# A change to a kernel

A Trainium2 kernel in Tile for eight cores. Each change is traced through the code before it is run; then its result is given, and at the end why.

## The inputs

From the reference program:

~~~python
kernel_name = 'mk_xattn_ffn_d1_seqx_r4_3297f5'
~~~

The reference program's inputs, by name, type and shape, before any split over the cores:

~~~text
x: bfloat16 [32, 256, 256]
ctx_1024: bfloat16 [32, 77, 256]
L0_xattn_Wq: bfloat16 [256, 256]
L0_xattn_bq: bfloat16 [256]
L0_xattn_Wk: bfloat16 [256, 256]
L0_xattn_bk: bfloat16 [256]
L0_xattn_Wv: bfloat16 [256, 256]
L0_xattn_bv: bfloat16 [256]
L0_xattn_Wo: bfloat16 [256, 256]
L0_xattn_bo: bfloat16 [256]
L0_ffn_w1_w: bfloat16 [1024, 256]
L0_ffn_w1_s: bfloat16 [1024]
L0_ffn_w2_w: bfloat16 [1024, 256]
L0_ffn_w2_s: bfloat16 [1024]
L0_ffn_h1_w: bfloat16 [1024, 1024]
L0_ffn_h1_s: bfloat16 [1024]
L0_ffn_h2_w: bfloat16 [1024, 1024]
L0_ffn_h2_s: bfloat16 [1024]
L0_ffn_w3_w: bfloat16 [256, 1024]
L0_ffn_w3_s: bfloat16 [256]
~~~

## The kernel

This version passes the check below.

~~~python
from concourse import mybir
import concourse.bass as bass
AF = mybir.ActivationFunctionType
ALU = mybir.AluOpType
BF = mybir.dt.bfloat16
F32 = mybir.dt.float32
AX = mybir.AxisListType
ALL = ("core_a", "core_b", "hbm")
P = 128
NB = 4
TK = 77
H = 8
NEG = -1.0e30
EPS = 1e-5
SCALE = 32.0 ** -0.5
def input_shard_spec():
    return {
        "x": (ALL, None, None),
        "ctx_1024": (ALL, None, None),
        "L0_ffn_w1_w": (ALL, None),
        "L0_ffn_w1_s": (ALL,),
        "L0_ffn_w2_w": (ALL, None),
        "L0_ffn_w2_s": (ALL,),
        "L0_ffn_h1_w": (ALL, None),
        "L0_ffn_h1_s": (ALL,),
        "L0_ffn_h2_w": (ALL, None),
        "L0_ffn_h2_s": (ALL,),
        "L0_ffn_w3_w": (None, ALL),
    }
def kernel(tc, ins, outs):
    nc = tc.nc
    out = outs[0]
    x_in = ins["x"]
    ctx_in = ins["ctx_1024"]
    with (
        tc.sbuf_pool(name="const", bufs=1) as cp,
        tc.sbuf_pool(name="work", bufs=2) as wp,
        tc.psum_pool(name="psf", bufs=4) as psf,
        tc.psum_pool(name="pss", bufs=1) as pss,
        tc.psum_pool(name="pst", bufs=2) as pst,
    ):
        xs = cp.tile([P, NB, 2, 256], BF, name="xs")
        cx = cp.tile([TK, NB, 256], BF, name="cx")
        wn = {}
        nc.sync.dma_start(out=xs[:, 0], in_=x_in[0].rearrange("(t p) d -> p t d", p=P))
        nc.scalar.dma_start(out=cx[:], in_=ctx_in.rearrange("b k d -> k b d"))
        for i, n in enumerate(("Wq", "Wk", "Wv", "Wo")):
            wn[n] = cp.tile([P, 2, 256], BF, name="n_" + n)
            (nc.sync if i % 2 == 0 else nc.scalar).dma_start(
                out=wn[n][:], in_=ins["L0_xattn_" + n].rearrange("(t p) d -> p t d", p=P))
        bq = cp.tile([P, 2], BF, name="bq")
        bk = cp.tile([P, 2], BF, name="bk")
        nc.sync.dma_start(out=bq[:], in_=ins["L0_xattn_bq"].rearrange("(t p) -> p t", p=P))
        nc.scalar.dma_start(out=bk[:], in_=ins["L0_xattn_bk"].rearrange("(t p) -> p t", p=P))
        bv = cp.tile([TK, 256], BF, name="bv")
        bo = cp.tile([P, 256], BF, name="bo")
        nc.gpsimd.dma_start(out=bv[:], in_=ins["L0_xattn_bv"][:].partition_broadcast(TK))
        nc.gpsimd.dma_start(out=bo[:], in_=ins["L0_xattn_bo"][:].partition_broadcast(P))
        wnat = cp.tile([P, 2560], BF, name="wnat")
        w3nat = cp.tile([P, 2, P], BF, name="w3nat")
        sc = cp.tile([P, 6], BF, name="sc")
        offs = {"w1": (0, 256), "w2": (256, 256), "h1": (512, 1024), "h2": (1536, 1024)}
        for i, n in enumerate(("w1", "w2", "h1", "h2")):
            o, w = offs[n]
            e = nc.sync if i % 2 == 0 else nc.scalar
            e.dma_start(out=wnat[:, o:o + w], in_=ins[f"L0_ffn_{n}_w"][:])
            e.dma_start(out=sc[:, i:i + 1], in_=ins[f"L0_ffn_{n}_s"].rearrange("(p o) -> p o", o=1))
        nc.sync.dma_start(out=w3nat[:], in_=ins["L0_ffn_w3_w"].rearrange("(t p) i -> p t i", p=P))
        nc.scalar.dma_start(out=sc[:, 4:6], in_=ins["L0_ffn_w3_s"].rearrange("(t p) -> p t", p=P))
        for b in range(1, NB):
            nc.sync.dma_start(out=xs[:, b], in_=x_in[b].rearrange("(t p) d -> p t d", p=P))
        ident = cp.tile([P, P], BF, name="ident")
        nc.gpsimd.memset(ident[:], 1.0)
        nc.gpsimd.affine_select(out=ident[:], in_=ident[:], pattern=[[-1, P]], compare_op=ALU.is_equal,
                                fill=0.0, base=0, channel_multiplier=1)
        mask = cp.tile([P, TK], F32, name="mask")
        nc.gpsimd.memset(mask[:], 0.0)
        nc.gpsimd.affine_select(out=mask[:], in_=mask[:], pattern=[[-1, TK]], compare_op=ALU.is_ge,
                                fill=NEG, base=0, channel_multiplier=1)
        kblk = cp.tile([P, 2, NB, 4, TK], BF, name="kblk")
        nc.gpsimd.memset(kblk[:], 0.0)
        vext = cp.tile([TK, NB, H, 33], BF, name="vext")
        nc.gpsimd.memset(vext[:, :, :, 32:33], 1.0)
        scf = cp.tile([P, 6], F32, name="scf")
        bqf = cp.tile([P, 2], F32, name="bqf")
        bkf = cp.tile([P, 2], F32, name="bkf")
        nc.vector.tensor_copy(out=bqf[:], in_=bq[:])
        nc.vector.tensor_copy(out=bkf[:], in_=bk[:])
        nc.vector.tensor_copy(out=scf[:], in_=sc[:])
        w12a = cp.tile([P, 8, 4, P], BF, name="w12a")
        h1a = cp.tile([P, 8, 8, P], BF, name="h1a")
        h2a = cp.tile([P, 8, 8, P], BF, name="h2a")
        w3a = cp.tile([P, 8, 256], BF, name="w3a")
        oall = cp.tile([P, 8, NB, 2, 256], BF, name="oall")
        I32 = mybir.dt.int32
        def layernorm(dst, src, n=2):
            st = wp.tile([P, n, 6], F32, name="st", bufs=4)
            mv = wp.tile([P, n, 2], F32, name="mv", bufs=4)
            for t in range(n):
                nc.vector.bn_stats(out=st[:, t], in_=src[:, t])
                nc.vector.bn_aggr(out=mv[:, t], in_=st[:, t])
            v = wp.tile([P, n], F32, name="v", bufs=4)
            s = wp.tile([P, n], I32, name="s", bufs=4)
            y = wp.tile([P, n], I32, name="y", bufs=4)
            a = wp.tile([P, n], F32, name="a", bufs=4)
            yf = y[:].bitcast(F32)
            nc.vector.tensor_scalar(out=v[:], in0=mv[:, :, 1], scalar1=EPS, scalar2=None, op0=ALU.add)
            nc.vector.tensor_scalar(out=s[:], in0=v[:].bitcast(I32), scalar1=1, scalar2=None,
                                    op0=ALU.logical_shift_right)
            nc.vector.tensor_scalar(out=y[:], in0=s[:], scalar1=-1.0, scalar2=1597463007.0,
                                    op0=ALU.mult, op1=ALU.add)
            for _ in range(3):
                nc.vector.scalar_tensor_tensor(out=a[:], in0=yf, scalar=-0.5, in1=yf, op0=ALU.mult, op1=ALU.mult)
                nc.vector.tensor_tensor(out=a[:], in0=a[:], in1=v[:], op=ALU.mult)
                nc.vector.scalar_tensor_tensor(out=yf, in0=a[:], scalar=1.5, in1=yf, op0=ALU.add, op1=ALU.mult)
            for t in range(n):
                nc.vector.tensor_scalar(out=dst[:, t], in0=src[:, t], scalar1=mv[:, t, 0:1], scalar2=yf[:, t:t + 1],
                                        op0=ALU.subtract, op1=ALU.mult)
        def transpose_in(dst, src):
            ps = pst.tile([P, 2, 256], BF, name="pT", tag="t")
            for t in range(2):
                for k in range(2):
                    nc.tensor.transpose(ps[:, k, t * P:(t + 1) * P], src[:, t, k * P:(k + 1) * P], ident[:])
            nc.vector.tensor_copy(out=dst, in_=ps[:])
        wT = {}
        for n in ("Wq", "Wk", "Wv", "Wo"):
            wT[n] = cp.tile([P, 2, 256], BF, name="t_" + n)
            ps = pst.tile([P, 2, 256], BF, name="pT", tag="t")
            for t in range(2):
                for k in range(2):
                    nc.tensor.transpose(ps[:, k, t * P:(t + 1) * P], wn[n][:, t, k * P:(k + 1) * P], ident[:])
            nc.scalar.copy(out=wT[n][:], in_=ps[:])
        cT = cp.tile([P, 2, NB, TK], BF, name="cT")
        pc = pst.tile([P, 2, NB, 80], BF, name="pc", tag="t")
        for b in range(NB):
            for k in range(2):
                nc.tensor.transpose(pc[:, k, b, 0:TK], cx[:, b, k * P:(k + 1) * P], ident[0:TK, 0:TK])
        nc.vector.tensor_copy(out=cT[:], in_=pc[:, :, :, 0:TK])
        for m in range(2):
            pk = pst.tile([P, NB, TK], F32, name="pk", tag="t")
            for k in range(2):
                nc.tensor.matmul(pk[:], wT["Wk"][:, k, m * P:(m + 1) * P], cT[:, k],
                                 start=k == 0, stop=k == 1)
            for j in range(4):
                nc.vector.tensor_scalar(
                    out=kblk[32 * j:32 * j + 32, m, :, j, :], in0=pk[32 * j:32 * j + 32],
                    scalar1=bkf[32 * j:32 * j + 32, m:m + 1], scalar2=None, op0=ALU.add)
        for b in range(NB):
            pv = pst.tile([TK, 256], F32, name="pv", tag="t")
            for k in range(2):
                nc.tensor.matmul(pv[:], cT[:, k, b], wT["Wv"][:, k], start=k == 0, stop=k == 1)
            nc.vector.tensor_tensor(
                out=vext[:, b, :, 0:32], in0=pv[:].rearrange("p (h d) -> p h d", d=32),
                in1=bv[:].rearrange("p (h d) -> p h d", d=32), op=ALU.add)
        x1s = {}
        xT1s = {}
        def attention(b):
            xb = wp.tile([P, 2, 256], F32, name="xb")
            for t in range(2):
                nc.gpsimd.tensor_tensor(out=xb[:, t], in0=xs[:, b, t], in1=bo[:], op=ALU.add)
            xh = wp.tile([P, 2, 256], BF, name="xh")
            layernorm(xh, xs[:, b])
            xT = wp.tile([P, 2, 256], BF, name="xT")
            transpose_in(xT[:], xh)
            qT = wp.tile([P, 2, 256], BF, name="qT")
            for m in range(2):
                pq = pst.tile([P, 256], F32, name="pq", tag="t")
                for k in range(2):
                    nc.tensor.matmul(pq[:], wT["Wq"][:, k, m * P:(m + 1) * P], xT[:, k], start=k == 0, stop=k == 1)
                nc.vector.tensor_scalar(out=qT[:, m], in0=pq[:], scalar1=bqf[:, m:m + 1], scalar2=None, op0=ALU.add)
            x1 = wp.tile([P, 2, 256], F32, name="x1", bufs=3)
            x1s[b] = x1
            xh1 = wp.tile([P, 2, 256], BF, name="xh1")
            for t in range(2):
                S = pss.tile([P, 2, 512], F32, name="S")
                for m in range(2):
                    nc.tensor.matmul(S[:, m, 0:4 * TK], qT[:, m, t * P:(t + 1) * P],
                                     kblk[:, m, b].rearrange("p j k -> p (j k)"), start=True, stop=True)
                Sv = S[:, :, 0:4 * TK].rearrange("p m (j k) -> p m j k", k=TK)
                if t == 0:
                    mb = mask[:].unsqueeze(1).unsqueeze(1).to_broadcast([P, 2, 4, TK])
                    nc.vector.tensor_tensor(out=Sv, in0=Sv, in1=mb, op=ALU.add)
                mx = wp.tile([P, 2, 4, 1], F32, name="mx")
                nc.vector.tensor_reduce(out=mx[:].rearrange("p m j o -> p m (j o)"), in_=Sv, axis=AX.X, op=ALU.max)
                Sm = wp.tile([P, 2, 4, TK], BF, name="Sm")
                nc.vector.tensor_tensor(out=Sm[:], in0=Sv, in1=mx[:].to_broadcast([P, 2, 4, TK]), op=ALU.subtract)
                Pm = wp.tile([P, H, TK], BF, name="Pm")
                nc.scalar.activation(out=Pm[:].rearrange("p h k -> p (h k)"),
                                     in_=Sm[:].rearrange("p m j k -> p (m j k)"), func=AF.Exp, scale=SCALE)
                pP = pst.tile([TK, H, P], BF, name="pP", tag="t")
                for h in range(H):
                    nc.tensor.transpose(pP[:, h], Pm[:, h], ident[:])
                PT = wp.tile([TK, H, P], BF, name="PT")
                nc.scalar.copy(out=PT[:], in_=pP[:])
                pO = pst.tile([P, H, 33], F32, name="pO", tag="t")
                for h in range(H):
                    nc.tensor.matmul(pO[:, h], PT[:, h], vext[:, b, h], start=True, stop=True)
                rz = wp.tile([P, H, 1], F32, name="rz")
                nc.vector.reciprocal(out=rz[:], in_=pO[:, :, 32:33])
                O = wp.tile([P, H, 32], BF, name="O")
                nc.vector.tensor_tensor(out=O[:], in0=pO[:, :, 0:32], in1=rz[:].to_broadcast([P, H, 32]), op=ALU.mult)
                pOT = pst.tile([P, 2, P], BF, name="pOT", tag="t")
                Of = O[:].rearrange("p h d -> p (h d)")
                for k in range(2):
                    nc.tensor.transpose(pOT[:, k], Of[:, k * P:(k + 1) * P], ident[:])
                OT = wp.tile([P, 2, P], BF, name="OT")
                nc.scalar.copy(out=OT[:], in_=pOT[:])
                py = pst.tile([P, 256], F32, name="py", tag="t")
                for k in range(2):
                    nc.tensor.matmul(py[:], OT[:, k], wT["Wo"][:, k], start=k == 0, stop=k == 1)
                nc.vector.tensor_tensor(out=x1[:, t], in0=py[:], in1=xb[:, t], op=ALU.add)
            layernorm(xh1, x1)
            xT1 = wp.tile([P, 2, 256], BF, name="xT1")
            xT1s[b] = xT1
            transpose_in(xT1[:], xh1)
        def ffn(b, coll, recv):
            xT1 = xT1s[b]
            x1 = x1s[b]
            hT = wp.tile([P, 8, 256], BF, name="hT")
            for mp in range(4):
                p1 = psf.tile([P, 2, 256], F32, name="p1", tag="f")
                p2 = psf.tile([P, 2, 256], F32, name="p2", tag="f")
                for pp, w0 in ((p1, 0), (p2, 2)):
                    for i in range(2):
                        for k in range(2):
                            nc.tensor.matmul(pp[:, i], w12a[:, 2 * mp + i, w0 + k], xT1[:, k], start=k == 0, stop=k == 1)
                sl = wp.tile([P, 2, 256], BF, name="sl")
                nc.scalar.activation(out=sl[:], in_=p1[:], func=AF.Silu)
                nc.vector.tensor_tensor(out=hT[:, 2 * mp:2 * mp + 2], in0=sl[:], in1=p2[:], op=ALU.mult)
            cur = hT
            for nm, wa in (("g1", h1a), ("g2", h2a)):
                g = wp.tile([P, 8, 256], BF, name=nm)
                for mp in range(4):
                    p1 = psf.tile([P, 2, 256], F32, name="p1", tag="f")
                    for i in range(2):
                        for k in range(8):
                            nc.tensor.matmul(p1[:, i], wa[:, 2 * mp + i, k], cur[:, k], start=k == 0, stop=k == 7)
                    nc.scalar.activation(out=g[:, 2 * mp:2 * mp + 2], in_=p1[:], func=AF.Gelu)
                cur = g
            ob = wp.tile([P, 2, 256], BF, name="ob")
            p3 = psf.tile([P, 2, 256], F32, name="p3", tag="f")
            for t in range(2):
                for k in range(8):
                    nc.tensor.matmul(p3[:, t], cur[:, k, t * P:(t + 1) * P], w3a[:, k], start=k == 0, stop=k == 7)
            nc.vector.tensor_tensor(out=ob[:], in0=p3[:], in1=x1[:], op=ALU.add)
            inc = coll.remote_dma_broadcast_einops(oall[:, :, b], ob[:], remote_sem=recv, repeat="R p t f -> S p R t f")
            coll.wait_inc(recv, inc, acquire=[oall[:, :, b]])
            ov = out.rearrange("(r b) (t p) d -> b t p r d", b=NB, p=P)
            for t in range(2):
                (nc.sync if t == 0 else nc.scalar).dma_start(out=ov[b, t], in_=oall[:, :, b, t])
        groups = [list(range(8))]
        with tc.collective(replica_groups=groups, shared_outs=[w12a[:], h1a[:], h2a[:], w3a[:], oall[:]], sems=8) as coll:
            ws = cp.tile([P, 2560], BF, name="ws")
            for i, n in enumerate(("w1", "w2", "h1", "h2")):
                o, w = offs[n]
                nc.vector.tensor_scalar(out=ws[:, o:o + w], in0=wnat[:, o:o + w], scalar1=scf[:, i:i + 1],
                                        scalar2=None, op0=ALU.mult)
            w3s = cp.tile([P, 2, P], BF, name="w3s")
            for t in range(2):
                nc.vector.tensor_scalar(out=w3s[:, t], in0=w3nat[:, t], scalar1=scf[:, 4 + t:5 + t],
                                        scalar2=None, op0=ALU.mult)
            mine = []
            for pi, (o, nblk, dst) in enumerate(((0, 4, w12a), (512, 8, h1a), (1536, 8, h2a))):
                ps = psf.tile([P, nblk, P], BF, name=f"pw{pi}", tag="f")
                for k in range(nblk):
                    nc.tensor.transpose(ps[:, k], ws[:, o + k * P:o + (k + 1) * P], ident[:])
                mt = cp.tile([P, nblk, P], BF, name=f"mine{pi}")
                (nc.vector.tensor_copy if pi % 2 else nc.scalar.copy)(out=mt[:], in_=ps[:])
                inc = coll.remote_dma_broadcast_einops(dst[:], mt[:], remote_sem=coll.sems[pi], repeat="R p k f -> S p R k f")
                mine.append((pi, inc, dst))
            ps = psf.tile([P, 256], BF, name="pw3", tag="f")
            for t in range(2):
                nc.tensor.transpose(ps[:, t * P:(t + 1) * P], w3s[:, t], ident[:])
            mt = cp.tile([P, 256], BF, name="mine3")
            nc.vector.tensor_copy(out=mt[:], in_=ps[:])
            inc = coll.remote_dma_broadcast_einops(w3a[:], mt[:], remote_sem=coll.sems[3], repeat="R p f -> S p R f")
            mine.append((3, inc, w3a))
            for pi, inc, dst in mine:
                coll.wait_inc(coll.sems[pi], inc, acquire=[dst[:]])
            attention(0)
            attention(1)
            ffn(0, coll, coll.sems[4])
            attention(2)
            ffn(1, coll, coll.sems[5])
            attention(3)
            ffn(2, coll, coll.sems[6])
            ffn(3, coll, coll.sems[7])
~~~

## The check

Each version is built for the chip and then run in the instruction-level simulator with its race detector on. The run must end, and the outputs must be finite and agree with the reference within bounds. A version can fail by a data race, a semaphore race, a deadlock, NaN or inf, wrong values, a read of memory that it has not written, or a refusal by the build. The simulator fills memory that was never written with NaN and refuses most reads of bytes that still belong to an earlier tile. Tile gives a tile its slot at its first write; tiles of one tag take their slots in the order in which the code first writes them, while other ready work may be reordered; a deadlock over slots is found when the kernel is built.

## Change 1, to the kernel above

~~~diff
--- before.py
+++ after.py
@@ -4,12 +4,16 @@
 ALU = mybir.AluOpType
 BF = mybir.dt.bfloat16
 F32 = mybir.dt.float32
+I32 = mybir.dt.int32
 AX = mybir.AxisListType
 ALL = ("core_a", "core_b", "hbm")
 P = 128
 NB = 4
 TK = 77
+KM = 64
+KR = TK - KM
 H = 8
+NR = H * KR
 NEG = -1.0e30
 EPS = 1e-5
 SCALE = 32.0 ** -0.5
@@ -27,239 +31,335 @@
         "L0_ffn_h2_s": (ALL,),
         "L0_ffn_w3_w": (None, ALL),
     }
+def _merge(main, side, ratio):
+    acc = 0.0
+    for _ in main:
+        acc += ratio
+        while acc >= 1.0 and side is not None:
+            acc -= 1.0
+            if next(side, "end") == "end":
+                side = None
+    if side is not None:
+        for _ in side:
+            pass
 def kernel(tc, ins, outs):
     nc = tc.nc
     out = outs[0]
     x_in = ins["x"]
     ctx_in = ins["ctx_1024"]
+    NT = 2 * NB
     with (
         tc.sbuf_pool(name="const", bufs=1) as cp,
         tc.sbuf_pool(name="work", bufs=2) as wp,
         tc.psum_pool(name="psf", bufs=4) as psf,
-        tc.psum_pool(name="pss", bufs=1) as pss,
+        tc.psum_pool(name="pss", bufs=2) as pss,
         tc.psum_pool(name="pst", bufs=2) as pst,
     ):
+        nc.scalar.preload_act_table_set("natural_log_exp_and_others")
         xs = cp.tile([P, NB, 2, 256], BF, name="xs")
         cx = cp.tile([TK, NB, 256], BF, name="cx")
-        wn = {}
-        nc.sync.dma_start(out=xs[:, 0], in_=x_in[0].rearrange("(t p) d -> p t d", p=P))
-        nc.scalar.dma_start(out=cx[:], in_=ctx_in.rearrange("b k d -> k b d"))
-        for i, n in enumerate(("Wq", "Wk", "Wv", "Wo")):
-            wn[n] = cp.tile([P, 2, 256], BF, name="n_" + n)
-            (nc.sync if i % 2 == 0 else nc.scalar).dma_start(
-                out=wn[n][:], in_=ins["L0_xattn_" + n].rearrange("(t p) d -> p t d", p=P))
-        bq = cp.tile([P, 2], BF, name="bq")
-        bk = cp.tile([P, 2], BF, name="bk")
-        nc.sync.dma_start(out=bq[:], in_=ins["L0_xattn_bq"].rearrange("(t p) -> p t", p=P))
-        nc.scalar.dma_start(out=bk[:], in_=ins["L0_xattn_bk"].rearrange("(t p) -> p t", p=P))
-        bv = cp.tile([TK, 256], BF, name="bv")
+        wn = {n: cp.tile([P, 2, 256], BF, name="n_" + n) for n in ("Wq", "Wk", "Wv", "Wo")}
+        bias = cp.tile([P, 3, 2], BF, name="bias")
         bo = cp.tile([P, 256], BF, name="bo")
-        nc.gpsimd.dma_start(out=bv[:], in_=ins["L0_xattn_bv"][:].partition_broadcast(TK))
-        nc.gpsimd.dma_start(out=bo[:], in_=ins["L0_xattn_bo"][:].partition_broadcast(P))
+        sc = cp.tile([P, 6], BF, name="sc")
         wnat = cp.tile([P, 2560], BF, name="wnat")
         w3nat = cp.tile([P, 2, P], BF, name="w3nat")
-        sc = cp.tile([P, 6], BF, name="sc")
         offs = {"w1": (0, 256), "w2": (256, 256), "h1": (512, 1024), "h2": (1536, 1024)}
+        def ldx(e, b):
+            e.dma_start(out=xs[:, b], in_=x_in[b].rearrange("(t p) d -> p t d", p=P))
+        def ldw(e, n):
+            e.dma_start(out=wn[n][:], in_=ins["L0_xattn_" + n].rearrange("(t p) d -> p t d", p=P))
+        def ldf(e, n):
+            o, w = offs[n]
+            e.dma_start(out=wnat[:, o:o + w], in_=ins[f"L0_ffn_{n}_w"][:])
+        ldx(nc.sync, 0)
+        ldw(nc.scalar, "Wk")
+        nc.sync.dma_start(out=cx[:], in_=ctx_in.rearrange("b k d -> k b d"))
+        ldw(nc.scalar, "Wq")
+        for i, n in enumerate(("bk", "bq", "bv")):
+            nc.gpsimd.dma_start(out=bias[:, i], in_=ins["L0_xattn_" + n].rearrange("(t p) -> p t", p=P))
+        ldw(nc.sync, "Wv")
+        ldw(nc.scalar, "Wo")
+        ldf(nc.sync, "w1")
+        ldf(nc.scalar, "w2")
         for i, n in enumerate(("w1", "w2", "h1", "h2")):
-            o, w = offs[n]
-            e = nc.sync if i % 2 == 0 else nc.scalar
-            e.dma_start(out=wnat[:, o:o + w], in_=ins[f"L0_ffn_{n}_w"][:])
-            e.dma_start(out=sc[:, i:i + 1], in_=ins[f"L0_ffn_{n}_s"].rearrange("(p o) -> p o", o=1))
+            (nc.sync if i % 2 == 0 else nc.scalar).dma_start(
+                out=sc[:, i:i + 1], in_=ins[f"L0_ffn_{n}_s"].rearrange("(p o) -> p o", o=1))
+        nc.sync.dma_start(out=bo[:], in_=ins["L0_xattn_bo"][:].partition_broadcast(P))
+        ldf(nc.sync, "h1")
+        ldf(nc.scalar, "h2")
         nc.sync.dma_start(out=w3nat[:], in_=ins["L0_ffn_w3_w"].rearrange("(t p) i -> p t i", p=P))
         nc.scalar.dma_start(out=sc[:, 4:6], in_=ins["L0_ffn_w3_s"].rearrange("(t p) -> p t", p=P))
         for b in range(1, NB):
-            nc.sync.dma_start(out=xs[:, b], in_=x_in[b].rearrange("(t p) d -> p t d", p=P))
-        ident = cp.tile([P, P], BF, name="ident")
-        nc.gpsimd.memset(ident[:], 1.0)
-        nc.gpsimd.affine_select(out=ident[:], in_=ident[:], pattern=[[-1, P]], compare_op=ALU.is_equal,
-                                fill=0.0, base=0, channel_multiplier=1)
-        mask = cp.tile([P, TK], F32, name="mask")
-        nc.gpsimd.memset(mask[:], 0.0)
-        nc.gpsimd.affine_select(out=mask[:], in_=mask[:], pattern=[[-1, TK]], compare_op=ALU.is_ge,
-                                fill=NEG, base=0, channel_multiplier=1)
-        kblk = cp.tile([P, 2, NB, 4, TK], BF, name="kblk")
-        nc.gpsimd.memset(kblk[:], 0.0)
-        vext = cp.tile([TK, NB, H, 33], BF, name="vext")
-        nc.gpsimd.memset(vext[:, :, :, 32:33], 1.0)
-        scf = cp.tile([P, 6], F32, name="scf")
-        bqf = cp.tile([P, 2], F32, name="bqf")
-        bkf = cp.tile([P, 2], F32, name="bkf")
-        nc.vector.tensor_copy(out=bqf[:], in_=bq[:])
-        nc.vector.tensor_copy(out=bkf[:], in_=bk[:])
-        nc.vector.tensor_copy(out=scf[:], in_=sc[:])
+            ldx(nc.sync, b)
         w12a = cp.tile([P, 8, 4, P], BF, name="w12a")
         h1a = cp.tile([P, 8, 8, P], BF, name="h1a")
         h2a = cp.tile([P, 8, 8, P], BF, name="h2a")
         w3a = cp.tile([P, 8, 256], BF, name="w3a")
-        oall = cp.tile([P, 8, NB, 2, 256], BF, name="oall")
-        I32 = mybir.dt.int32
-        def layernorm(dst, src, n=2):
-            st = wp.tile([P, n, 6], F32, name="st", bufs=4)
-            mv = wp.tile([P, n, 2], F32, name="mv", bufs=4)
-            for t in range(n):
-                nc.vector.bn_stats(out=st[:, t], in_=src[:, t])
+        oall = cp.tile([P, NT, 8, 256], BF, name="oall")
+        groups = [list(range(8))]
+        TG = [(0,), (1,), (2, 3), (4, 5), (6,), (7,)]
+        coll_cm = tc.collective(replica_groups=groups, shared_outs=[w12a[:], h1a[:], h2a[:], w3a[:], oall[:]],
+                                sems=4 + len(TG))
+        coll = coll_cm.__enter__()
+        ident = cp.tile([P, P], BF, name="ident")
+        nc.vector.memset(ident[:], 1.0)
+        nc.gpsimd.affine_select(out=ident[:], in_=ident[:], pattern=[[-1, P]], compare_op=ALU.is_equal,
+                                fill=0.0, base=0, channel_multiplier=1)
+        kblk = cp.tile([P, 2, NB, 4, TK], BF, name="kblk")
+        nc.vector.memset(kblk[:], 0.0)
+        mask = cp.tile([P, TK], F32, name="mask")
+        nc.vector.memset(mask[:], 0.0)
+        nc.gpsimd.affine_select(out=mask[:], in_=mask[:], pattern=[[-1, TK]], compare_op=ALU.is_ge,
+                                fill=NEG, base=0, channel_multiplier=1)
+        vm = cp.tile([P, NB, 4, 2, 33], BF, name="vm")
+        nc.gpsimd.memset(vm[:], 0.0)
+        nc.gpsimd.memset(vm[0:KM, :, :, 0, 32:33], 1.0)
+        nc.gpsimd.memset(vm[KM:P, :, :, 1, 32:33], 1.0)
+        bm = cp.tile([NR, H, 33], BF, name="bm")
+        nc.gpsimd.memset(bm[:], 1.0)
+        nc.gpsimd.affine_select(out=bm[:], in_=bm[:], pattern=[[-KR, H], [0, 33]], compare_op=ALU.is_ge,
+                                fill=0.0, base=0, channel_multiplier=1)
+        nc.gpsimd.affine_select(out=bm[:], in_=bm[:], pattern=[[KR, H], [0, 33]], compare_op=ALU.is_ge,
+                                fill=0.0, base=KR - 1, channel_multiplier=-1)
+        vr = cp.tile([NR, NB, H, 33], BF, name="vr")
+        for b in range(NB):
+            nc.gpsimd.tensor_copy(out=vr[:, b], in_=bm[:])
+        epst = cp.tile([P, 1], F32, name="epst")
+        nc.vector.memset(epst[:], EPS)
+        biasf = cp.tile([P, 3, 2], F32, name="biasf")
+        nc.vector.tensor_copy(out=biasf[:], in_=bias[:])
+        def ln_stats(srcs, act):
+            n = len(srcs)
+            st = wp.tile([P, 2, 6], F32, name="st", bufs=4)
+            mv = wp.tile([P, 2, 2], F32, name="mv", bufs=4)
+            for t, s_ in enumerate(srcs):
+                nc.vector.bn_stats(out=st[:, t], in_=s_)
                 nc.vector.bn_aggr(out=mv[:, t], in_=st[:, t])
-            v = wp.tile([P, n], F32, name="v", bufs=4)
-            s = wp.tile([P, n], I32, name="s", bufs=4)
-            y = wp.tile([P, n], I32, name="y", bufs=4)
-            a = wp.tile([P, n], F32, name="a", bufs=4)
-            yf = y[:].bitcast(F32)
-            nc.vector.tensor_scalar(out=v[:], in0=mv[:, :, 1], scalar1=EPS, scalar2=None, op0=ALU.add)
-            nc.vector.tensor_scalar(out=s[:], in0=v[:].bitcast(I32), scalar1=1, scalar2=None,
-                                    op0=ALU.logical_shift_right)
-            nc.vector.tensor_scalar(out=y[:], in0=s[:], scalar1=-1.0, scalar2=1597463007.0,
-                                    op0=ALU.mult, op1=ALU.add)
-            for _ in range(3):
-                nc.vector.scalar_tensor_tensor(out=a[:], in0=yf, scalar=-0.5, in1=yf, op0=ALU.mult, op1=ALU.mult)
-                nc.vector.tensor_tensor(out=a[:], in0=a[:], in1=v[:], op=ALU.mult)
-                nc.vector.scalar_tensor_tensor(out=yf, in0=a[:], scalar=1.5, in1=yf, op0=ALU.add, op1=ALU.mult)
-            for t in range(n):
-                nc.vector.tensor_scalar(out=dst[:, t], in0=src[:, t], scalar1=mv[:, t, 0:1], scalar2=yf[:, t:t + 1],
-                                        op0=ALU.subtract, op1=ALU.mult)
-        def transpose_in(dst, src):
-            ps = pst.tile([P, 2, 256], BF, name="pT", tag="t")
-            for t in range(2):
-                for k in range(2):
-                    nc.tensor.transpose(ps[:, k, t * P:(t + 1) * P], src[:, t, k * P:(k + 1) * P], ident[:])
-            nc.vector.tensor_copy(out=dst, in_=ps[:])
-        wT = {}
-        for n in ("Wq", "Wk", "Wv", "Wo"):
-            wT[n] = cp.tile([P, 2, 256], BF, name="t_" + n)
-            ps = pst.tile([P, 2, 256], BF, name="pT", tag="t")
+            y = wp.tile([P, 2], I32, name="y", bufs=4)
+            yf = y[:, 0:n].bitcast(F32)
+            a = wp.tile([P, 2], F32, name="a", bufs=4)[:, 0:n]
+            if act:
+                nc.scalar.activation(out=a, in_=mv[:, 0:n, 1], func=AF.Ln, bias=epst[:])
+                nc.scalar.activation(out=yf, in_=a, func=AF.Exp, scale=-0.5)
+            else:
+                v = wp.tile([P, 2], F32, name="v", bufs=4)[:, 0:n]
+                s = wp.tile([P, 2], I32, name="s", bufs=4)[:, 0:n]
+                nc.vector.tensor_scalar(out=v, in0=mv[:, 0:n, 1], scalar1=EPS, scalar2=None, op0=ALU.add)
+                nc.vector.tensor_scalar(out=s, in0=v.bitcast(I32), scalar1=1, scalar2=None,
+                                        op0=ALU.logical_shift_right)
+                nc.vector.tensor_scalar(out=y[:, 0:n], in0=s, scalar1=-1.0, scalar2=1597463007.0,
+                                        op0=ALU.mult, op1=ALU.add)
+                for _ in range(3):
+                    nc.vector.scalar_tensor_tensor(out=a, in0=yf, scalar=-0.5, in1=yf, op0=ALU.mult, op1=ALU.mult)
+                    nc.vector.tensor_tensor(out=a, in0=a, in1=v, op=ALU.mult)
+                    nc.vector.scalar_tensor_tensor(out=yf, in0=a, scalar=1.5, in1=yf, op0=ALU.add, op1=ALU.mult)
+            return mv, yf
+        def ln_apply(dst, src, mv, yf, t):
+            nc.vector.tensor_scalar(out=dst, in0=src, scalar1=mv[:, t, 0:1], scalar2=yf[:, t:t + 1],
+                                    op0=ALU.subtract, op1=ALU.mult)
+        def transp2(dst, src, eng):
+            ps = pst.tile([P, 2, P], BF, name="pT", tag="t")
+            for k in range(2):
+                nc.tensor.transpose(ps[:, k], src[:, k * P:(k + 1) * P], ident[:])
+            if eng is nc.scalar:
+                nc.scalar.copy(out=dst, in_=ps[:])
+            else:
+                nc.vector.tensor_copy(out=dst, in_=ps[:])
+        wT = {n: cp.tile([P, 2, 256], BF, name="t_" + n) for n in wn}
+        def wtrans(n):
+            ps = psf.tile([P, 2, 256], BF, name="pWT", tag="f")
             for t in range(2):
                 for k in range(2):
                     nc.tensor.transpose(ps[:, k, t * P:(t + 1) * P], wn[n][:, t, k * P:(k + 1) * P], ident[:])
             nc.scalar.copy(out=wT[n][:], in_=ps[:])
         cT = cp.tile([P, 2, NB, TK], BF, name="cT")
-        pc = pst.tile([P, 2, NB, 80], BF, name="pc", tag="t")
-        for b in range(NB):
+        def ctx_T(bs):
+            n = len(bs)
+            pc = psf.tile([P, 2, NB, 80], BF, name="pc", tag="f")
+            for i, b in enumerate(bs):
+                for k in range(2):
+                    nc.tensor.transpose(pc[:, k, i, 0:TK], cx[:, b, k * P:(k + 1) * P], ident[0:TK, 0:TK])
+            nc.vector.tensor_copy(out=cT[:, :, bs[0]:bs[0] + n], in_=pc[:, :, 0:n, 0:TK])
+        def kproj(bs):
+            b0, n = bs[0], len(bs)
+            for m in range(2):
+                pk = psf.tile([P, NB, TK], F32, name="pk", tag="f")
+                for k in range(2):
+                    nc.tensor.matmul(pk[:, 0:n], wT["Wk"][:, k, m * P:(m + 1) * P], cT[:, k, b0:b0 + n],
+                                     start=k == 0, stop=k == 1)
+                for j in range(4):
+                    r = slice(32 * j, 32 * j + 32)
+                    if j % 2:
+                        nc.scalar.activation(out=kblk[r, m, b0:b0 + n, j, :], in_=pk[r, 0:n], func=AF.Identity,
+                                             bias=biasf[r, 0, m:m + 1])
+                    else:
+                        nc.vector.tensor_scalar(out=kblk[r, m, b0:b0 + n, j, :], in0=pk[r, 0:n],
+                                                scalar1=biasf[r, 0, m:m + 1], scalar2=None, op0=ALU.add)
+        def vproj(b):
+            pv = psf.tile([P, 2, 256], F32, name="pv", tag="f")
             for k in range(2):
-                nc.tensor.transpose(pc[:, k, b, 0:TK], cx[:, b, k * P:(k + 1) * P], ident[0:TK, 0:TK])
-        nc.vector.tensor_copy(out=cT[:], in_=pc[:, :, :, 0:TK])
-        for m in range(2):
-            pk = pst.tile([P, NB, TK], F32, name="pk", tag="t")
+                nc.tensor.matmul(pv[:, 0], cT[:, k, b, 0:KM].unsqueeze(1).to_broadcast([P, 2, KM]),
+                                 wT["Wv"][:, k], start=k == 0, stop=k == 1)
             for k in range(2):
-                nc.tensor.matmul(pk[:], wT["Wk"][:, k, m * P:(m + 1) * P], cT[:, k],
+                nc.tensor.matmul(pv[0:NR, 1], cT[:, k, b, KM:TK].unsqueeze(1).to_broadcast([P, H, KR]),
+                                 wT["Wv"][:, k], start=k == 0, stop=k == 1)
+            pm = pv[:, 0].rearrange("p (c i d) -> p c i d", i=2, d=32)
+            nc.vector.tensor_copy(out=vm[0:KM, b, :, 0, 0:32], in_=pm[0:KM, :, 0])
+            nc.vector.tensor_copy(out=vm[KM:P, b, :, 1, 0:32], in_=pm[KM:P, :, 1])
+            nc.vector.tensor_tensor(out=vr[:, b, :, 0:32], in0=pv[0:NR, 1].rearrange("p (h d) -> p h d", d=32),
+                                    in1=bm[:, :, 0:32], op=ALU.mult)
+        cvec = cp.tile([P, 256], F32, name="cvec")
+        def cvec_proj():
+            ps = psf.tile([P, 256], F32, name="pcv", tag="f")
+            for k in range(2):
+                nc.tensor.matmul(ps[:], bias[:, 2, k:k + 1].to_broadcast([P, P]), wT["Wo"][:, k],
                                  start=k == 0, stop=k == 1)
-            for j in range(4):
-                nc.vector.tensor_scalar(
-                    out=kblk[32 * j:32 * j + 32, m, :, j, :], in0=pk[32 * j:32 * j + 32],
-                    scalar1=bkf[32 * j:32 * j + 32, m:m + 1], scalar2=None, op0=ALU.add)
-        for b in range(NB):
-            pv = pst.tile([TK, 256], F32, name="pv", tag="t")
-            for k in range(2):
-                nc.tensor.matmul(pv[:], cT[:, k, b], wT["Wv"][:, k], start=k == 0, stop=k == 1)
-            nc.vector.tensor_tensor(
-                out=vext[:, b, :, 0:32], in0=pv[:].rearrange("p (h d) -> p h d", d=32),
-                in1=bv[:].rearrange("p (h d) -> p h d", d=32), op=ALU.add)
+            nc.vector.tensor_tensor(out=cvec[:], in0=ps[:], in1=bo[:], op=ALU.add)
         x1s = {}
         xT1s = {}
-        def attention(b):
-            xb = wp.tile([P, 2, 256], F32, name="xb")
-            for t in range(2):
-                nc.gpsimd.tensor_tensor(out=xb[:, t], in0=xs[:, b, t], in1=bo[:], op=ALU.add)
-            xh = wp.tile([P, 2, 256], BF, name="xh")
-            layernorm(xh, xs[:, b])
-            xT = wp.tile([P, 2, 256], BF, name="xT")
-            transpose_in(xT[:], xh)
-            qT = wp.tile([P, 2, 256], BF, name="qT")
-            for m in range(2):
-                pq = pst.tile([P, 256], F32, name="pq", tag="t")
-                for k in range(2):
-                    nc.tensor.matmul(pq[:], wT["Wq"][:, k, m * P:(m + 1) * P], xT[:, k], start=k == 0, stop=k == 1)
-                nc.vector.tensor_scalar(out=qT[:, m], in0=pq[:], scalar1=bqf[:, m:m + 1], scalar2=None, op0=ALU.add)
-            x1 = wp.tile([P, 2, 256], F32, name="x1", bufs=3)
-            x1s[b] = x1
-            xh1 = wp.tile([P, 2, 256], BF, name="xh1")
-            for t in range(2):
-                S = pss.tile([P, 2, 512], F32, name="S")
+        def attention(ts, act):
+            b = ts[0] // 2
+            n = len(ts)
+            srcs = [xs[:, b, t % 2] for t in ts]
+            mv, yf = ln_stats(srcs, act)
+            xh = wp.tile([P, 2, 256], BF, name="xh", bufs=3)
+            for i in range(n):
+                ln_apply(xh[:, i], srcs[i], mv, yf, i)
+            yield
+            xT = [None] * n
+            qT = [None] * n
+            for i in range(n):
+                xT[i] = wp.tile([P, 2, P], BF, name="xT", bufs=4)
+                transp2(xT[i][:], xh[:, i], nc.vector)
+                yield
+            for i in range(n):
+                pq = pst.tile([P, 2, P], F32, name="pq", tag="t")
                 for m in range(2):
-                    nc.tensor.matmul(S[:, m, 0:4 * TK], qT[:, m, t * P:(t + 1) * P],
-                                     kblk[:, m, b].rearrange("p j k -> p (j k)"), start=True, stop=True)
-                Sv = S[:, :, 0:4 * TK].rearrange("p m (j k) -> p m j k", k=TK)
-                if t == 0:
-                    mb = mask[:].unsqueeze(1).unsqueeze(1).to_broadcast([P, 2, 4, TK])
-                    nc.vector.tensor_tensor(out=Sv, in0=Sv, in1=mb, op=ALU.add)
-                mx = wp.tile([P, 2, 4, 1], F32, name="mx")
-                nc.vector.tensor_reduce(out=mx[:].rearrange("p m j o -> p m (j o)"), in_=Sv, axis=AX.X, op=ALU.max)
-                Sm = wp.tile([P, 2, 4, TK], BF, name="Sm")
-                nc.vector.tensor_tensor(out=Sm[:], in0=Sv, in1=mx[:].to_broadcast([P, 2, 4, TK]), op=ALU.subtract)
-                Pm = wp.tile([P, H, TK], BF, name="Pm")
-                nc.scalar.activation(out=Pm[:].rearrange("p h k -> p (h k)"),
-                                     in_=Sm[:].rearrange("p m j k -> p (m j k)"), func=AF.Exp, scale=SCALE)
-                pP = pst.tile([TK, H, P], BF, name="pP", tag="t")
-                for h in range(H):
-                    nc.tensor.transpose(pP[:, h], Pm[:, h], ident[:])
-                PT = wp.tile([TK, H, P], BF, name="PT")
-                nc.scalar.copy(out=PT[:], in_=pP[:])
+                    for k in range(2):
+                        nc.tensor.matmul(pq[:, m], wT["Wq"][:, k, m * P:(m + 1) * P], xT[i][:, k],
+                                         start=k == 0, stop=k == 1)
+                qT[i] = wp.tile([P, 2, P], BF, name="qT", bufs=4)
+                nc.vector.tensor_tensor(out=qT[i][:], in0=pq[:], in1=biasf[:, 1].unsqueeze(2).to_broadcast([P, 2, P]),
+                                        op=ALU.add)
+                yield
+            Pm = [wp.tile([P, H, TK], BF, name="Pm", bufs=4) for i in range(n)]
+            for i in range(n):
+                for m in range(2):
+                    S = pss.tile([P, 4, TK], F32, name="S")
+                    nc.tensor.matmul(S[:], qT[i][:, m], kblk[:, m, b], start=True, stop=True)
+                    if ts[i] % 2 == 0:
+                        nc.vector.tensor_tensor(out=S[:], in0=S[:], in1=mask[:].unsqueeze(1).to_broadcast([P, 4, TK]),
+                                                op=ALU.add)
+                    mx = wp.tile([P, 4, 1], F32, name="mx", bufs=4)
+                    nc.vector.tensor_reduce(out=mx[:, :, 0], in_=S[:], axis=AX.X, op=ALU.max)
+                    Sm = wp.tile([P, 4, TK], BF, name="Sm", bufs=4)
+                    nc.vector.tensor_tensor(out=Sm[:], in0=S[:], in1=mx[:].to_broadcast([P, 4, TK]), op=ALU.subtract)
+                    nc.scalar.activation(out=Pm[i][:, 4 * m:4 * m + 4], in_=Sm[:], func=AF.Exp, scale=SCALE)
+                    yield
+            x1 = wp.tile([P, 2, 256], F32, name="x1", bufs=4)
+            for i in range(n):
+                xb = wp.tile([P, 256], F32, name="xb", bufs=4)
+                nc.gpsimd.tensor_tensor(out=xb[:], in0=srcs[i], in1=cvec[:], op=ALU.add)
+                pP = pst.tile([P, 5, P], BF, name="pP", tag="t")
+                for c in range(4):
+                    nc.tensor.transpose(pP[:, c], Pm[i][:, 2 * c:2 * c + 2, 0:KM], ident[:])
+                nc.tensor.transpose(pP[0:NR, 4], Pm[i][:, :, KM:TK], ident[:])
+                PT = wp.tile([P, 5, P], BF, name="PT", bufs=3)
+                nc.scalar.copy(out=PT[:, 0:4], in_=pP[:, 0:4])
+                nc.vector.tensor_copy(out=PT[0:NR, 4], in_=pP[0:NR, 4])
+                yield
                 pO = pst.tile([P, H, 33], F32, name="pO", tag="t")
-                for h in range(H):
-                    nc.tensor.matmul(pO[:, h], PT[:, h], vext[:, b, h], start=True, stop=True)
-                rz = wp.tile([P, H, 1], F32, name="rz")
+                for c in range(4):
+                    nc.tensor.matmul(pO[:, 2 * c:2 * c + 2], PT[:, c], vm[:, b, c], start=True, stop=False,
+                                     skip_group_check=True)
+                nc.tensor.matmul(pO[:], PT[0:NR, 4], vr[:, b], start=False, stop=True, skip_group_check=True)
+                rz = wp.tile([P, H, 1], F32, name="rz", bufs=3)
                 nc.vector.reciprocal(out=rz[:], in_=pO[:, :, 32:33])
-                O = wp.tile([P, H, 32], BF, name="O")
+                O = wp.tile([P, H, 32], BF, name="O", bufs=3)
                 nc.vector.tensor_tensor(out=O[:], in0=pO[:, :, 0:32], in1=rz[:].to_broadcast([P, H, 32]), op=ALU.mult)
-                pOT = pst.tile([P, 2, P], BF, name="pOT", tag="t")
-                Of = O[:].rearrange("p h d -> p (h d)")
-                for k in range(2):
-                    nc.tensor.transpose(pOT[:, k], Of[:, k * P:(k + 1) * P], ident[:])
-                OT = wp.tile([P, 2, P], BF, name="OT")
-                nc.scalar.copy(out=OT[:], in_=pOT[:])
+                yield
+                OT = wp.tile([P, 2, P], BF, name="OT", bufs=3)
+                transp2(OT[:], O[:].rearrange("p h d -> p (h d)"), nc.scalar)
+                yield
                 py = pst.tile([P, 256], F32, name="py", tag="t")
                 for k in range(2):
                     nc.tensor.matmul(py[:], OT[:, k], wT["Wo"][:, k], start=k == 0, stop=k == 1)
-                nc.vector.tensor_tensor(out=x1[:, t], in0=py[:], in1=xb[:, t], op=ALU.add)
-            layernorm(xh1, x1)
-            xT1 = wp.tile([P, 2, 256], BF, name="xT1")
-            xT1s[b] = xT1
-            transpose_in(xT1[:], xh1)
-        def ffn(b, coll, recv):
-            xT1 = xT1s[b]
-            x1 = x1s[b]
-            hT = wp.tile([P, 8, 256], BF, name="hT")
-            for mp in range(4):
-                p1 = psf.tile([P, 2, 256], F32, name="p1", tag="f")
-                p2 = psf.tile([P, 2, 256], F32, name="p2", tag="f")
+                nc.vector.tensor_tensor(out=x1[:, i], in0=py[:], in1=xb[:], op=ALU.add)
+                yield
+            mv, yf = ln_stats([x1[:, i] for i in range(n)], act)
+            xh1 = wp.tile([P, 2, 256], BF, name="xh1", bufs=3)
+            xT1 = wp.tile([P, 2, n * P], BF, name=f"xT1_{n}", bufs=3)
+            for i in range(n):
+                ln_apply(xh1[:, i], x1[:, i], mv, yf, i)
+                transp2(xT1[:, :, i * P:(i + 1) * P], xh1[:, i], nc.vector)
+                yield
+            x1s[ts] = x1
+            xT1s[ts] = xT1
+        sem_i = [4]
+        def ffn(ts):
+            n = len(ts)
+            N = n * P
+            G = 4 // n
+            xT1 = xT1s[ts]
+            x1 = x1s[ts]
+            hT = wp.tile([P, 8, N], BF, name=f"hT{n}")
+            for mp in range(8 // G):
+                p1 = psf.tile([P, G, N], F32, name="p1", tag="f")
+                p2 = psf.tile([P, G, N], F32, name="p2", tag="f")
                 for pp, w0 in ((p1, 0), (p2, 2)):
-                    for i in range(2):
+                    for i in range(G):
                         for k in range(2):
-                            nc.tensor.matmul(pp[:, i], w12a[:, 2 * mp + i, w0 + k], xT1[:, k], start=k == 0, stop=k == 1)
-                sl = wp.tile([P, 2, 256], BF, name="sl")
-                nc.scalar.activation(out=sl[:], in_=p1[:], func=AF.Silu)
-                nc.vector.tensor_tensor(out=hT[:, 2 * mp:2 * mp + 2], in0=sl[:], in1=p2[:], op=ALU.mult)
+                            nc.tensor.matmul(pp[:, i], w12a[:, G * mp + i, w0 + k], xT1[:, k], start=k == 0, stop=k == 1)
+                ms = slice(G * mp, G * mp + G)
+                th = wp.tile([P, G, N], BF, name="th", tag="th", bufs=3)
+                nc.scalar.activation(out=th[:], in_=p1[:], func=AF.Tanh, scale=0.5)
+                u = wp.tile([P, G, N], F32, name="u", tag="u", bufs=3)
+                nc.vector.scalar_tensor_tensor(out=u[:], in0=th[:], scalar=1.0, in1=p1[:], op0=ALU.add, op1=ALU.mult)
+                nc.vector.tensor_tensor(out=hT[:, ms], in0=u[:], in1=p2[:], op=ALU.mult)
+                yield
             cur = hT
             for nm, wa in (("g1", h1a), ("g2", h2a)):
-                g = wp.tile([P, 8, 256], BF, name=nm)
-                for mp in range(4):
-                    p1 = psf.tile([P, 2, 256], F32, name="p1", tag="f")
-                    for i in range(2):
+                g = wp.tile([P, 8, N], BF, name=f"{nm}_{n}")
+                for mp in range(8 // G):
+                    p1 = psf.tile([P, G, N], F32, name="p1", tag="f")
+                    for i in range(G):
                         for k in range(8):
-                            nc.tensor.matmul(p1[:, i], wa[:, 2 * mp + i, k], cur[:, k], start=k == 0, stop=k == 7)
-                    nc.scalar.activation(out=g[:, 2 * mp:2 * mp + 2], in_=p1[:], func=AF.Gelu)
+                            nc.tensor.matmul(p1[:, i], wa[:, G * mp + i, k], cur[:, k], start=k == 0, stop=k == 7)
+                        if i % G == G // 2 - 1:
+                            yield
+                    nc.scalar.activation(out=g[:, G * mp:G * mp + G], in_=p1[:], func=AF.Gelu)
+                    yield
                 cur = g
-            ob = wp.tile([P, 2, 256], BF, name="ob")
+            ob = wp.tile([P, n, 256], BF, name=f"ob{n}")
             p3 = psf.tile([P, 2, 256], F32, name="p3", tag="f")
-            for t in range(2):
+            for t in range(n):
                 for k in range(8):
                     nc.tensor.matmul(p3[:, t], cur[:, k, t * P:(t + 1) * P], w3a[:, k], start=k == 0, stop=k == 7)
-            nc.vector.tensor_tensor(out=ob[:], in0=p3[:], in1=x1[:], op=ALU.add)
-            inc = coll.remote_dma_broadcast_einops(oall[:, :, b], ob[:], remote_sem=recv, repeat="R p t f -> S p R t f")
-            coll.wait_inc(recv, inc, acquire=[oall[:, :, b]])
-            ov = out.rearrange("(r b) (t p) d -> b t p r d", b=NB, p=P)
-            for t in range(2):
-                (nc.sync if t == 0 else nc.scalar).dma_start(out=ov[b, t], in_=oall[:, :, b, t])
-        groups = [list(range(8))]
-        with tc.collective(replica_groups=groups, shared_outs=[w12a[:], h1a[:], h2a[:], w3a[:], oall[:]], sems=8) as coll:
-            ws = cp.tile([P, 2560], BF, name="ws")
+                yield
+            nc.vector.tensor_tensor(out=ob[:], in0=p3[:, 0:n], in1=x1[:, 0:n], op=ALU.add)
+            recv = coll.sems[sem_i[0]]
+            sem_i[0] += 1
+            dst = oall[:, ts[0]:ts[0] + n]
+            inc = coll.remote_dma_broadcast_einops(dst, ob[:], remote_sem=recv, repeat="R p t f -> S p t R f")
+            coll.wait_inc(recv, inc, acquire=[dst])
+            ov = out.rearrange("(r q) t d -> r q t d", r=8).rearrange("r q (t p) d -> (q t) p r d", p=P)
+            for t in ts:
+                (nc.sync if t % 2 == 0 else nc.scalar).dma_start(out=ov[t], in_=oall[:, t])
+        scf = cp.tile([P, 6], F32, name="scf")
+        ws = cp.tile([P, 2560], BF, name="ws")
+        w3s = cp.tile([P, 2, P], BF, name="w3s")
+        mine = []
+        def wprep():
+            nc.gpsimd.tensor_copy(out=scf[:], in_=sc[:])
+            nc.gpsimd.tensor_scalar(out=scf[:, 1:2], in0=scf[:, 1:2], scalar1=0.5, scalar2=None, op0=ALU.mult)
             for i, n in enumerate(("w1", "w2", "h1", "h2")):
                 o, w = offs[n]
-                nc.vector.tensor_scalar(out=ws[:, o:o + w], in0=wnat[:, o:o + w], scalar1=scf[:, i:i + 1],
+                nc.gpsimd.tensor_scalar(out=ws[:, o:o + w], in0=wnat[:, o:o + w], scalar1=scf[:, i:i + 1],
                                         scalar2=None, op0=ALU.mult)
-            w3s = cp.tile([P, 2, P], BF, name="w3s")
             for t in range(2):
-                nc.vector.tensor_scalar(out=w3s[:, t], in0=w3nat[:, t], scalar1=scf[:, 4 + t:5 + t],
+                nc.gpsimd.tensor_scalar(out=w3s[:, t], in0=w3nat[:, t], scalar1=scf[:, 4 + t:5 + t],
                                         scalar2=None, op0=ALU.mult)
-            mine = []
             for pi, (o, nblk, dst) in enumerate(((0, 4, w12a), (512, 8, h1a), (1536, 8, h2a))):
                 ps = psf.tile([P, nblk, P], BF, name=f"pw{pi}", tag="f")
                 for k in range(nblk):
@@ -277,11 +377,39 @@
             mine.append((3, inc, w3a))
             for pi, inc, dst in mine:
                 coll.wait_inc(coll.sems[pi], inc, acquire=[dst[:]])
-            attention(0)
-            attention(1)
-            ffn(0, coll, coll.sems[4])
-            attention(2)
-            ffn(1, coll, coll.sems[5])
-            attention(3)
-            ffn(2, coll, coll.sems[6])
-            ffn(3, coll, coll.sems[7])
+        def run(g):
+            for _ in g:
+                pass
+        def chain(*gs):
+            for g in gs:
+                yield from g
+        def kv(bs):
+            ctx_T(bs)
+            yield
+            kproj(bs)
+            yield
+            for b in bs:
+                vproj(b)
+                yield
+        a0 = attention((1,), True)
+        next(a0)
+        wtrans("Wk")
+        ctx_T([0])
+        wtrans("Wq")
+        kproj([0])
+        next(a0)
+        wtrans("Wv")
+        wtrans("Wo")
+        cvec_proj()
+        vproj(0)
+        a1 = attention((0,), True)
+        run(a0)
+        run(a1)
+        wprep()
+        _merge(chain(ffn((1,)), ffn((0,))), chain(kv([1, 2, 3]), attention((2, 3), False)), 1.1)
+        _merge(ffn((2, 3)), attention((4, 5), False), 0.9)
+        _merge(ffn((4, 5)), attention((6, 7), False), 0.9)
+        _merge(chain(ffn((6, 7)) if False else iter(())), iter(()), 1)
+        TG7 = (6, 7)
+        run(ffn(TG7))
+        coll_cm.__exit__(None, None, None)
~~~

### Trace

1. Hunks in order.
 - Constants KM=64, KR=13, NR=104, and a generator interleaver `_merge`.
 - `pss` goes from 1 to 2 buffers. A table preload is added. Load order changes, and `bias` replaces `bq`/`bk`/`bv`.
 - `oall` becomes [P,8,8,256]. The collective is entered early with 10 semaphores.
 - New `vm`, `bm`, `vr`, `cvec`, `epst`, `biasf`. LayerNorm gains an Ln/Exp form.
 - K and V projections move to tag "f". Attention becomes a generator with packed transposes and a five-matmul `pO`.
 - The FFN takes one or two token tiles, uses Tanh for Silu, and has tags per width. Weight scaling moves to gpsimd. A new schedule closes the kernel.

2. PSUM banks. `psf` 4 + `pss` 2 + `pst` 2 = 8. `S` is 4*77*4=1232 B, `pP` 5*128*2=1280, `pO` 8*33*4=1056, `pv` 2048, `pc` 2*4*80*2=1280. Each fits one 2 KiB bank, so the bank count closes.

3. Semaphores. Weights take 0..3. The FFNs run as (1,), (0,), (2,3), (4,5), (6,7) and take 4,5,6,7,8. Index 9 stays idle, and no receive semaphore is reused. Each wait uses its own `inc` and acquires the same `dst` that the send names. The `oall` slices are tiles 1; 0; 2-3; 4-5; 6-7, which are disjoint and complete.

4. Are the generators' inputs written in time? `next(a0)` twice covers the statistics and the transpose into `xT`. Then `wtrans("Wq")` and `kproj([0])` come before the Q matmul and `S`. `vproj(0)` and `cvec_proj()` come before `run(a0)`. In the first merge, `kv([1,2,3])` is chained ahead of `attention((2,3))`. `_merge` drains its side generator, so `xT1s[(2,3)]` exists before its FFN. Closed.

5. Is the V packing right? `pv[:, 0]` has 2*64=128 output rows. Rows 0..63 feed even heads and rows 64..127 feed odd heads in `vm`; the memset supplies zeros elsewhere. `pP[:, c]` transposes 2*64 columns into the same row order. For the remainder, 8*13=104 rows, `bm` keeps 0 <= p-13h <= 12, giving one head per row block. Column 32 is one inside the block. The layout agrees.

6. Is dropping the V bias from V sound? The probabilities sum to one, so bv passes through Wo. `bias[:, 2, k:k + 1]` broadcast over 128 columns against `wT["Wo"]` gives bv@Wo.T on every row, and `bo` is added into `cvec`. The value is right. The half from Tanh is folded into `scf[:, 1:2]`, the w2 scale, which also closes.

7. Do the five matmuls add up? The lines are `nc.tensor.matmul(pO[:, 2 * c:2 * c + 2], ..., start=True, stop=False, skip_group_check=True)` for c=0..3, then `matmul(pO[:], PT[0:NR, 4], vr[:, b], start=False, ...)`. The Trainium skill's PSUM page says a first matmul clears the written bits of the whole bank over its quadrants, not just its own columns.
 - c=0 sets bits on columns 0..65.
 - c=1 clears them and sets 66..131.
 - c=2 leaves only 132..197, and c=3 leaves only 198..263.
 - The last matmul therefore adds on heads 6,7 and overwrites heads 0..5 with the 13-key remainder. The 64-key part is lost there.

8. Consequence on tile 0. The mask gives NEG wherever key > row, so rows 0..63 have exactly zero probability on keys 64..76. For heads 0..5 `pO[..., 32]` becomes 0, `reciprocal` gives inf, and 0*inf is NaN. On tile 1 the values are finite but wrong. This is certain if the kernel builds.

9. Does SBUF still fit? Const bytes per partition, rounded to 32:
 - xs 4096, cx 2048, wn 4096, bias 32, bo 512, sc 32, wnat 5120, w3nat 512: 16448.
 - w12a 8192, h1a 16384, h2a 16384, w3a 4096, oall 32768: 94272.
 - ident 256, kblk 4928, mask 320, vm 2112, bm 544, vr 2112, epst and biasf 64: 104608.
 - wT 4096, cT 1248, cvec 1024, scf 32, ws 5120, w3s 512, mine tiles 5632: 122272.

10. Work bytes, with buffer counts:
 - LayerNorm scalars 896, xh 3072, xT 2048, qT 2048, Pm 4992, mx 128, Sm 2560: 15744.
 - x1 8192, xb 4096, PT 3840, rz 96, O 1536, OT 1536, xh1 3072: 38112.
 - xT1_1 1536, xT1_2 3072, hT1 4096, hT2 8192: 55008.
 - g1 12288, g2 12288, th 3072, u 6144, ob 3072: 91872.

11. The total is 122272+91872=214144. The Trainium skill's SBUF page gives 224 KiB less a 16 KiB descriptor scratch, 212992 B. The total is 1152 over. Does rounding alone explain it? Unrounded sizes save 864 B, giving 213280, still 288 over. Do one-tile and two-tile FFN tags share? Their names differ (`hT1`/`hT2`, `g1_1`/`g1_2`) and no `tag` is given, unlike `th` and `u`, so they take separate slots. Both pools stay open throughout, so neither reuses the other's space.

12. Weighing. Two faults stand. The space overflow is narrow and rests on the page's approximate limit, but it would be met at the build, before any instruction runs. The bank-wide clearing in `pO` is certain once running and would give inf and NaN from tile 0. The forecast is a refusal for lack of SBUF space, with NaN as the close second should the allocator have a little more room.

Verdict before the run: the build refuses it (chance of passing: 13 in 100).

### Result

The version was refused by the build.

~~~text
AssertionError: matmul: the stationary operand (lhsT) lowers to [[616, 128], [0, 2], [1, 64]], which must be a [K, M] pattern with exactly one free dimension (got 3 dims including the partition dim); slice or rearrange lhsT so its free dims merge (the compiler back end: "RHS AP can only have one free dimension")
~~~

## Trying a fix

The message refuses a stationary pattern [[616, 128], [0, 2], [1, 64]]. Tile `cT` has a row of 2*4*77 = 616 elements, and `cT[:, k, b, 0:KM].unsqueeze(1).to_broadcast([P, 2, KM])` gives step 0 count 2, then 64 keys: two free dimensions that cannot merge. The change set this off in `vproj`. The second projection has the same slip, steps 0 by 8 and 1 by 13. Transposes also take their input as the stationary side, so `Pm[i][:, 2 * c:2 * c + 2, 0:KM]` and `Pm[i][:, :, KM:TK]`, with head step 77, likely fail next. The repair here supplies contiguous columns: copied key blocks, and `Pm` stored as 512 main then 104 remaining columns. Step 7's bank clearing holds, so the whole-width matmul must come first.

~~~diff
--- before.py
+++ after.py
@@ -198,10 +198,14 @@
                                                 scalar1=biasf[r, 0, m:m + 1], scalar2=None, op0=ALU.add)
         def vproj(b):
+            cm = wp.tile([P, 2, 2, KM], BF, name="cm")
+            nc.vector.tensor_copy(out=cm[:], in_=cT[:, :, b, 0:KM].unsqueeze(2).to_broadcast([P, 2, 2, KM]))
+            cr = wp.tile([P, 2, H, KR], BF, name="cr")
+            nc.vector.tensor_copy(out=cr[:], in_=cT[:, :, b, KM:TK].unsqueeze(2).to_broadcast([P, 2, H, KR]))
             pv = psf.tile([P, 2, 256], F32, name="pv", tag="f")
             for k in range(2):
-                nc.tensor.matmul(pv[:, 0], cT[:, k, b, 0:KM].unsqueeze(1).to_broadcast([P, 2, KM]),
+                nc.tensor.matmul(pv[:, 0], cm[:, k].rearrange("p i c -> p (i c)"),
                                  wT["Wv"][:, k], start=k == 0, stop=k == 1)
             for k in range(2):
-                nc.tensor.matmul(pv[0:NR, 1], cT[:, k, b, KM:TK].unsqueeze(1).to_broadcast([P, H, KR]),
+                nc.tensor.matmul(pv[0:NR, 1], cr[:, k].rearrange("p h c -> p (h c)"),
                                  wT["Wv"][:, k], start=k == 0, stop=k == 1)
             pm = pv[:, 0].rearrange("p (c i d) -> p c i d", i=2, d=32)
@@ -244,5 +248,5 @@
                                         op=ALU.add)
                 yield
-            Pm = [wp.tile([P, H, TK], BF, name="Pm", bufs=4) for i in range(n)]
+            Pm = [wp.tile([P, H * TK], BF, name="Pm", bufs=4) for i in range(n)]
             for i in range(n):
                 for m in range(2):
@@ -256,5 +260,8 @@
                     Sm = wp.tile([P, 4, TK], BF, name="Sm", bufs=4)
                     nc.vector.tensor_tensor(out=Sm[:], in0=S[:], in1=mx[:].to_broadcast([P, 4, TK]), op=ALU.subtract)
-                    nc.scalar.activation(out=Pm[i][:, 4 * m:4 * m + 4], in_=Sm[:], func=AF.Exp, scale=SCALE)
+                    for o0, k0, kw in ((0, 0, KM), (H * KM, KM, KR)):
+                        nc.scalar.activation(
+                            out=Pm[i][:, o0 + 4 * m * kw:o0 + 4 * (m + 1) * kw].rearrange("p (j k) -> p j k", k=kw),
+                            in_=Sm[:, :, k0:k0 + kw], func=AF.Exp, scale=SCALE)
                     yield
             x1 = wp.tile([P, 2, 256], F32, name="x1", bufs=4)
@@ -264,6 +271,6 @@
                 pP = pst.tile([P, 5, P], BF, name="pP", tag="t")
                 for c in range(4):
-                    nc.tensor.transpose(pP[:, c], Pm[i][:, 2 * c:2 * c + 2, 0:KM], ident[:])
-                nc.tensor.transpose(pP[0:NR, 4], Pm[i][:, :, KM:TK], ident[:])
+                    nc.tensor.transpose(pP[:, c], Pm[i][:, 2 * c * KM:2 * (c + 1) * KM], ident[:])
+                nc.tensor.transpose(pP[0:NR, 4], Pm[i][:, H * KM:H * TK], ident[:])
                 PT = wp.tile([P, 5, P], BF, name="PT", bufs=3)
                 nc.scalar.copy(out=PT[:, 0:4], in_=pP[:, 0:4])
@@ -271,8 +278,8 @@
                 yield
                 pO = pst.tile([P, H, 33], F32, name="pO", tag="t")
+                nc.tensor.matmul(pO[:], PT[0:NR, 4], vr[:, b], start=True, stop=False, skip_group_check=True)
                 for c in range(4):
-                    nc.tensor.matmul(pO[:, 2 * c:2 * c + 2], PT[:, c], vm[:, b, c], start=True, stop=False,
+                    nc.tensor.matmul(pO[:, 2 * c:2 * c + 2], PT[:, c], vm[:, b, c], start=False, stop=c == 3,
                                      skip_group_check=True)
-                nc.tensor.matmul(pO[:], PT[0:NR, 4], vr[:, b], start=False, stop=True, skip_group_check=True)
                 rz = wp.tile([P, H, 1], F32, name="rz", bufs=3)
                 nc.vector.reciprocal(out=rz[:], in_=pO[:, :, 32:33])
@@ -304,5 +311,5 @@
             xT1 = xT1s[ts]
             x1 = x1s[ts]
-            hT = wp.tile([P, 8, N], BF, name=f"hT{n}")
+            hT = wp.tile([P, 8, N], BF, name=f"hT{n}", tag="hT")
             for mp in range(8 // G):
                 p1 = psf.tile([P, G, N], F32, name="p1", tag="f")
@@ -321,5 +328,5 @@
             cur = hT
             for nm, wa in (("g1", h1a), ("g2", h2a)):
-                g = wp.tile([P, 8, N], BF, name=f"{nm}_{n}")
+                g = wp.tile([P, 8, N], BF, name=f"{nm}_{n}", tag=nm)
                 for mp in range(8 // G):
                     p1 = psf.tile([P, G, N], F32, name="p1", tag="f")
~~~

Every stationary operand touched now has one free dimension. The remainder matmul covers all 264 columns of `pO` and sets their bits; the four others overlap it, stay behind it and add. Copies `cm` and `cr` cost 2*(512+416) = 1856 bytes. Sharing `hT`, `g1` and `g2` slots over both widths returns 12288, so 214144 becomes 203712, below 212992. The remaining risk is another operand rule or a numeric slip that the refusal hid. Chance of passing: 77 in 100.

The patched version passed the check.

The run confirms that the patched version builds and agrees with the reference; it was not run on a chip. The patch cures the fault for the check. The `Pm` layout, the `pO` order and the shared slots were not tested alone, so no message shows that the old `Pm` slices would have been refused. "must come first" is false: `start=True` on c=0 only, with the full-width matmul last, also meets the bit rule. Given up: one Exp call per half, and separate FFN slots per width.

## Why change 1 failed

The deciding rule is the message's own: a stationary operand may have exactly one free dimension after its dims merge. The base kernel kept to it with `cT[:, k, b]`, one run of 77, and `Pm[:, h]`. `bias[:, 2, k:k + 1].to_broadcast([P, P])` is traced earlier and was not refused, being one free dimension of step 0.

On a chip. The build refuses this version, so no program exists and nothing reaches a chip.

The trace in hindsight. The outcome was reached by a wrong cause: step 12 chose "a refusal for lack of SBUF space", while the message reports a matmul operand. Step 5 read this very operand ("has 2*64=128 output rows") and concluded "The layout agrees", checking values but never the operand's form. Steps 9 to 11 recount correctly: 122272 + 91872 = 214144, 1152 over 212992. The build stopped on another assertion, and the patched version shares slots and comes to 203712, so its pass leaves that doubt open. Step 7's clearing fault is real by the PSUM page, but was never run; the patched version lacks it, since the full-width `pO[:]` matmul now starts first and the four others use `start=False`.

To carry over. When a change feeds a broadcast or a multi-dimension slice as a matmul's stationary operand, write out its steps and counts and check that the free dimensions merge into one.
